# A change to a kernel

A Trainium2 kernel in raw Bass. Each change is traced through the code before it is run; then its result is given, and at the end why.

## The inputs

The reference program's inputs, by name, type and shape:

~~~text
x: float32 [32, 8, 256, 256]
L0_conv_W1: float32 [71, 32]
L0_conv_b1: float32 [32]
L0_conv_W2: float32 [32, 8]
L0_conv_b2: float32 [8]
L1_conv_fc0_w: float32 [4, 10, 4]
L1_conv_fc0_b: float32 [40]
L1_conv_w_w: float32 [4, 4, 10, 10]
L1_conv_w_b: float32 [4, 40]
L1_conv_sp_w1: float32 [4, 4, 10, 10, 12, 12, 2]
L1_conv_sp_w2: float32 [4, 4, 10, 10, 12, 12, 2]
L1_conv_betas: float32 [4, 4]
L1_conv_fc1_w: float32 [4, 128, 10]
L1_conv_fc1_b: float32 [512]
L1_conv_fc2_w: float32 [4, 2, 128]
L1_conv_fc2_b: float32 [8]
~~~

## The kernel

This version passes the check below. Parts that the changes do not touch are left out, as marked.

~~~python
from contextlib import ExitStack
import numpy as np
import concourse.bass as bass
from concourse import mybir
from concourse.alu_op_type import AluOpType as ALU
F32 = mybir.dt.float32
ACT = mybir.ActivationFunctionType
C, H, W = 8, 256, 256
HID = 32
G, SC, WID = 4, 2, 10
CH = G * WID
LAYERS = 4
KX, KY = 24, 12
MODES = 2 * KY
FF = 128
PIX = H * W
ROW2 = 2 * W
NQ = 16
UNITS = 8
CHUNKS = 8
NBLK = 3
CROWS = 64
YY = 22
XROWS = 264
PART = YY * W
SLOT = 4 * PART
PU = YY // 2
PIECES = ((0, 4), (4, 8), (8, 11))
BLOCKS = NBLK * G
EPS = 1e-5
SHRINK = 1.1
def block_rows():
    return np.array([[[CROWS * c + YY * k + y for y in range(YY)] for k in range(NBLK)] for c in range(4)])
def row_modes():
    return np.concatenate([np.arange(KX // 2), np.arange(-KX // 2, 0)])
def part_row(c, k, y):
    return CROWS * c + YY * k + y if k < NBLK and YY * k + y < CROWS else None
def row_table(rows):
    out = np.zeros((len(rows), 3, KX))
    for p, row in enumerate(rows):
        if row is not None:
            turn = 2 * np.pi / H * row * row_modes()
            out[p] = np.cos(turn), np.sin(turn), -np.sin(turn)
    return out
def fourier_tables():
    ky = np.arange(KY)
    row = 2 * np.pi / H * np.outer(np.arange(H), row_modes())
# ... lines 48 to 52 left out
    steps += [row_table([128 * j + 16 * (q // 4) + 4 * r + q % 4 if j < 2 else None for j, q in cell]) for r in range(4)]
    fwd_row = np.stack(steps, 1).reshape(128, -1)
    fwd_col = np.tile(np.concatenate([c, -s], 1).reshape(8, 32, 2 * KY).transpose(1, 0, 2), (4, 1, 1))
    rows = block_rows().reshape(-1) % H
    inv_row = np.zeros((128, 2, rows.size))
    weight = np.where(ky == 0, 1.0, 2.0)[:, None] / (H * W)
    inv_col = np.zeros((128, W))
    for r in range(4):
        inv_row[32 * r:32 * r + KX, 0] = np.cos(row[rows]).T
        inv_row[32 * r:32 * r + KX, 1] = np.sin(row[rows]).T
        inv_col[32 * r:32 * r + KY] = weight * c.T
        inv_col[32 * r + KY:32 * r + 2 * KY] = -weight * s.T
    f = lambda a: np.ascontiguousarray(a, np.float32)
    return f(fwd_row), f(fwd_col), f(inv_row), f(inv_col)
def grid_axes():
    return [np.linspace(0.0, 1.0, n, dtype=np.float32) for n in (H, W)]
def grid_rows():
    gx, gy = grid_axes()
    rows = np.zeros((20, PART))
    for c in range(4):
        rows[4 * c:4 * c + 3] = np.repeat(gx[np.minimum(block_rows()[c], H - 1)], W, axis=1)
        rows[4 * c + 3] = np.tile(gy, YY)
    return rows.astype(np.float32)
def grid_modes():
    gx, gy = (a.astype(np.float64) for a in grid_axes())
    modes = np.zeros((G, 32, 3, 2, KY, 2))
    for n, image in enumerate((np.outer(gx, np.ones(W)), np.outer(np.ones(H), gy), np.ones((H, W)))):
        f = np.fft.rfft2(image)[:, :KY]
        f = np.concatenate([f[:KX // 2], f[-KX // 2:]])
        modes[:, :KX, n, 0] = np.stack([f.real, -f.imag], -1)
        modes[:, :KX, n, 1] = np.stack([f.imag, f.real], -1)
    return modes.reshape(128, 3, 4 * KY).astype(np.float32)
def turn_columns():
    pick = np.zeros((4, 32, 4 + 3, KX), np.float32)
    for a in range(4):
        for n in [a, 4, 5 + a // 2]:
            pick[a, :KX, n] = np.eye(KX)
    return pick.reshape(128, 7 * KX)
def group_mean():
    g = (np.arange(128) % C) // SC
    to = np.stack([g, np.arange(128) // 32, np.arange(128) % 32 // (NBLK * SC)])
    return np.where(g[:, None, None] == to[None], G / 128.0, 0.0).astype(np.float32)
def split_signs():
    inside = np.ones((128, 7), np.float32)
    inside[128 - C:, 0] = 0.0
    inside[:, 1] = np.arange(128) % 32 < NBLK * C
    inside[:, 2] = 1.0 - inside[:, 1]
    inside[:, 3:] = 0.0
    for r in range(4):
        for n, k in enumerate(row_modes()):
            re, im = ((1, 0), (0, 1), (-1, 0), (0, -1))[k % 4]
            inside[32 * r + n, 3:] = re, im, -im, 1 - 2 * (k % 2)
    return inside
def kept(k, a, b):
    return min(2 * (b - a), min(YY, CROWS - YY * k) - 2 * a)
def program(nc, nb, x, conv1_w, conv1_b, conv2_w, conv2_b, lift_t, lift_b, lift_g, mix_w, mix_b, spec_w, betas,
            fc1_w, fc1_b, fc2_w, fc2_b, fwd_row, turn_id, fwd_col, inv_row, inv_col, grid, gridf, gmean, signs, out):
    with ExitStack() as ctx:
        def sb(name, shape, dt=F32):
            return ctx.enter_context(nc.sbuf_tensor(name, shape, dt))
        def sem(name):
            return ctx.enter_context(nc.semaphore(name))
        x1_d = nc.dram_tensor("x1_d", [C, XROWS, W], F32, kind="Internal")
        scr_d = nc.dram_tensor("scr_d", [2048], F32, kind="Internal")
# ... lines 117 to 119 left out
        WORK = 18432
        work = sb("work", [128, WORK])
# ... lines 122 to 136 left out
        F_AT, FX_AT, FS_AT = 12288, 1024, 1120
        fsb = work[:, F_AT:F_AT + 480].rearrange("p (c f) -> p c f", c=WID)
        ring = [work[:, 12800 + 480 * n:13280 + 480 * n] for n in range(4)]
        fx = work[:, FX_AT:FX_AT + 96].rearrange("p (c f) -> p c f", c=SC)
        fs = work[:, FS_AT:FS_AT + 48]
        prod = [work[:, 1536 + 480 * n:2016 + 480 * n] for n in range(2)]
        acc = work[:, 2560:3040]
        rot = work[:, 4096:7168].rearrange("p (t o c m) -> p t o c m", t=2, o=12, c=4)
        keep = sb("keep", [128, 960])
        accl = keep[:, 0:480]
        wl = keep[:, 480:960].rearrange("p (n f) -> p n f", n=SC)
# ... lines 148 to 152 left out
        mix13 = sb("mix13", [128, 2, 32]); mix2 = sb("mix2", [128, G, 32])
        power = sb("power", [128, 3])
        beta = sb("beta", [128, 12]); sp = sb("sp", [128, 12]); spt = sb("spt", [128, 12]); rsp = sb("rsp", [128, 12])
        fscale = sb("fscale", [128, LAYERS]); bias = sb("bias", [128, WID, LAYERS])
        biasn = sb("biasn", [128, LAYERS, 12]); fsc = sb("fsc", [128, 2, 3, WID])
        f1w = sb("f1w", [128, NBLK, G, FF]); f2w = sb("f2w", [128, NBLK, G, 32]); f2b = sb("f2b", [128, 1])
        rtab = sb("rtab", [128, 7, 3, KX]); sums = sb("sums", [128, 7, KX]); fcol = sb("fcol", [128, 8, 2 * KY])
        invr = sb("invr", [128, 2, NBLK * 4 * YY]); invc = sb("invc", [128, W])
        gm = sb("gm", [128, 3, 128]); inside = sb("inside", [128, 7]); flat = sb("flat", [128, 4 * KY])
        stats = sb("stats", [128, CHUNKS, 6]); mv = sb("mv", [128, 16])
        PS = ctx.enter_context(nc.psum_tensor("PS", [128, 8, 512], F32))
        gnps = [PS[:, 3, 0:6], PS[:, 7, 0:6]]
# ... lines 165 to 184 left out
        FFP = PU * BLOCKS - G
        OUTS = [16 * sum(1 for c in range(4) for k in range(NBLK) if kept(k, a, b) > 0) for a, b in PIECES]
        OUT = sum(OUTS)
        LOADED = 16 * NQ
        OPERANDS = 16 * (2 * NQ + 2)
        LIFTED = 16 * (4 + 4)
        X1_CH = XROWS * W
        TR = (LAYERS - 1) * PU
        PR = 1 + (LAYERS - 1) * WID
        WSP = 16 * 16
# ... lines 195 to 207 left out
        consts = [(c1b[:, :], conv1_b), (c2w[:, :], conv2_w), (c2b[:, :], conv2_b),
                  (liftt[:, CH - 16:32], lift_t[:, CH - 16:32]),
                  *[(liftt[:, k:CH - 16:NBLK], lift_t[:, C * k:C * k + C]) for k in range(NBLK)], (liftb, lift_b), (lg, lift_g), (gridm, gridf), (mixb, mix_b),
                  (mixw0, mix_w[:, 0, :]), (beta[:, :], betas), (f1b, fc1_b), (raw2, fc2_w), (f2b[:, :], fc2_b),
                  (rtab[:, :, :, :], fwd_row), (sums[:, :, :], turn_id), (fcol[:, :, :], fwd_col), (invr[:, :, :], inv_row),
                  (invc[:, :], inv_col), (gm[:, :, :], gmean), (inside[:, :], signs), (flat[:, :], gridf[:, 2, :])]
        conv_taps = [(r, par, dy, dx) for r in range(4) for par in range(2) for dy in range(3) for dx in range(3)
                     if (dy, dx) != (1, 1)]
        LOADS = 16 * (len(consts) + len(conv_taps) + 6 * BLOCKS + 4 * BLOCKS + G)
        SETUP_V = 5
# ... lines 218 to 220 left out
        def group_of(a, n):
            return (a + 4 * n) // WID
        def pixel_bank(lay, u):
            return 0 if u == PU - 1 and lay < LAYERS - 1 else 4 * ((u + 1) % 2)
        def inverse_banks(t, engine):
            first, count = 4 * (t % 2), 4 if t < 2 else 2
            return (first, first + count // 2) if engine == 0 else (first + count // 2, first + count)
        def inverse_part(t, engine):
            b0, b1 = inverse_banks(t, engine)
            o = 4 * t + b0 % 4
            return (bass.AP(gst, NBLK * YY * o, [[128 * YY, 128], [NBLK * YY, b1 - b0], [32 * YY, 4], [1, NBLK * YY]]),
                    bass.AP(PS, 512 * b0, [[4096, 128], [512, b1 - b0], [NBLK * YY, 4], [1, NBLK * YY]]))
        def fc_bank(p, r):
            return 4 * (p % 2) + r - 1 if r else 3
        def unit(u):
            return hmem[:, :].rearrange("p (s z) -> p s z", s=4)[:, :, u * ROW2:u * ROW2 + ROW2]
        block = ctx.enter_context(nc.Block())
        def combed(dram, start, rows, channel=PIX):
            return bass.AP(dram, start, [[W, rows], [channel, C], [1, W]])
        @block.sync
        def _(sp_):
            for dst, src in consts:
                sp_.dma_start(dst, src, allow_slow_non_contiguous=True).then_inc(s_w, 16)
            sp_.dma_start(wspec[:, :], spec_w[0, :, :]).then_inc(s_wsp, 16)
            sp_.wait_ge(s_set, 1)
# ... lines 246 to 250 left out
            sp_.wait_ge(s_set, 4)
            sp_.dma_start(bass.AP(scr_d, 0, [[1, NBLK * CH], [1, 1]]), mixb[:, 0:1]).then_inc(s_out0, 16)
            for n in range(LAYERS):
                sp_.dma_start(bass.AP(scr_d, 128 + 128 * n, [[1, 128], [1, 1]]), fscale[:, n:n + 1]).then_inc(s_out0, 16)
            for g in range(G):
                sp_.dma_start(bass.AP(scr_d, 640 + FF * g, [[1, FF], [1, 1]]), f1b[:, g:g + 1]).then_inc(s_out0, 16)
            sp_.wait_ge(s_out0, 16 * (1 + LAYERS + G))
            for g in range(G):
                sp_.dma_start(bias0[32 * g:32 * g + 1, :], bass.AP(scr_d, WID * g, [[WID, 1], [1, WID]])).then_inc(s_back, 16)
            for n in range(LAYERS):
                for g in range(G):
# ... lines 262 to 267 left out
            def load(i, n):
                kind, q = divmod(n, NQ)
                at, cols = i * (C * PIX), slice(q * W, q * W + W)
                if kind == 0:
                    sp_.dma_start(xt[:, cols], combed(x, at + NQ * q * W, NQ)).then_inc(s_x, 16)
                elif kind == 1 and q == 0:
                    sp_.dma_start(aboves[C:128, cols], combed(x, at, NQ - 1)).then_inc(s_cop, 16)
                elif kind == 1:
                    sp_.dma_start(aboves[:, cols], combed(x, at + (NQ * q - 1) * W, NQ)).then_inc(s_cop, 16)
                elif kind == 2 and q == NQ - 1:
                    sp_.dma_start(belows[0:128 - C, cols], combed(x, at + (NQ * q + 1) * W, NQ - 1)).then_inc(s_cop, 16)
                elif kind == 2:
                    sp_.dma_start(belows[:, cols], combed(x, at + (NQ * q + 1) * W, NQ)).then_inc(s_cop, 16)
                else:
                    p = 120 + 4 * q
                    sp_.dma_start(belows[p:p + 4, (NQ - 1) * W:NQ * W], grid[16:20, 0:W]).then_inc(s_cop, 16)
            PARTS = 3 * NQ + 2
            PACE = 6
            def image(i, following):
# ... lines 287 to 289 left out
                def part_of(t):
                    return max(0, t - 1) // 4
                def lift(c):
                    sp_.wait_ge(s_x1st[c], (i + 1) * (16 * sum(1 for t in range(NQ) if part_of(t) == c)))
                    sp_.dma_start(lifted[32 * c:32 * c + NBLK * C, :],
                                  bass.AP(x1_d, CROWS * c * W, [[X1_CH, C], [YY * W, NBLK], [1, PART]])).then_inc(s_lift, 16)
                for u in range(UNITS):
                    sp_.wait_ge(s_x1, i * UNITS + (u + 1 + HEAD_X1))
# ... lines 298 to 304 left out
                for l in range(1, LAYERS):
                    sp_.wait_ge(s_ot, i * 4 + l)
                    for a in range(4):
                        for g in range(G):
                            ns = [n for n in range(WID) if group_of(a, n) == g]
                            c = a + 4 * ns[0] - WID * g
                            sp_.dma_start(
                                wspec[32 * a:32 * a + 32, 240 * ns[0]:240 * ns[0] + 240 * len(ns)].rearrange(
                                    "p (n f) -> p n f", f=240),
                                spec_w[l, 32 * g:32 * g + 32, :].rearrange("p (c f) -> p c f", f=240)[
                                    :, c:c + 4 * len(ns) - 3:4, :]).then_inc(s_wsp, 16)
                def rows_of(dram, start, channel, c, k, a, n):
                    return bass.AP(dram, start + (CROWS * c + YY * k + 2 * a) * W, [[channel, C], [1, n * W]])
                def residual(q):
                    a, b = PIECES[q]
                    for c in range(4):
                        for k in range(NBLK):
                            p, n = 32 * c + C * k, kept(k, a, b)
                            if n > 0:
                                sp_.dma_start(xo[q % 2][p:p + C, 0:n * W], rows_of(x1_d, 0, X1_CH, c, k, a, n)).then_inc(s_xr[q % 2], 16)
                def store(q):
                    a, b = PIECES[q]
                    sp_.wait_ge(s_fo, i * PU + (b + HEAD_FO))
                    for c in range(4):
                        for k in range(NBLK):
                            p, n = 32 * c + C * k, kept(k, a, b)
                            if n > 0:
                                sp_.dma_start(rows_of(out, i * (C * PIX), PIX, c, k, a, n), xo[q % 2][p:p + C, 0:n * W]
                                              ).then_inc(s_out, 16)
# ... lines 334 to 348 left out
            for g in range(G):
                sp_.dma_start(bass.AP(scr_d, 1152 + 40 * g, [[40, 1], [1, 40]]),
                              bias[32 * g:32 * g + 1, :, :].rearrange("p o l -> p (o l)")).then_inc(s_bo, 16)
            sp_.dma_start(bass.AP(x1_d, PIX, [[X1_CH, C], [1, X1_CH - PIX]]), lifted[0:C, 0:X1_CH - PIX]).then_inc(s_pad, 16)
            for n in range(PARTS):
                load(0, n)
            sp_.wait_ge(s_bo, 16 * G)
            for t in range(4):
                many = 3 if t < 2 else 2
                for l in range(LAYERS):
                    for g in range(G):
                        sp_.dma_start(biasn[32 * t:32 * t + 1, l, 3 * g:3 * g + many],
                                      bass.AP(scr_d, 1152 + 40 * g + LAYERS * t + l, [[1, 1], [16, many]]),
                                      allow_slow_non_contiguous=True).then_inc(s_bi, 16)
            sp_.wait_ge(s_pad, 16)
            if nb > 1:
# ... lines 365 to 369 left out
        def _(pe):
            pe.wait_ge(s_w, LOADS)
            pe.wait_ge(s_set, 1)
            for c in range(4):
                nc.tensor.matmul(PS[32 * c:32 * c + 32, 0, 0:NBLK * CH], liftt, mixw0, start=True, stop=True,
                                 tile_position=(0, 32 * c))
            nc.tensor.matmul(PS[0:NBLK * CH, 1, 0:1], mixw0, liftb, start=True, stop=True).then_inc(s_set0, 1)
            pe.wait_ge(s_set, SETUP_V)
            pe.sem_inc(s_mm2, HEAD_MM2)
            def group_sum(n, r, at):
                pe.wait_ge(s_stin, at + (r + 1))
                for layout in range(3):
                    mm = nc.tensor.matmul(gnps[n][:, 2 * layout + r:2 * layout + r + 1], gm[:, layout, :], mv[:, 3 * r:3 * r + 1],
                                          start=True, stop=True)
                mm.then_inc(s_stps, 1)
            for r in range(2):
                group_sum(0, r, 0)
            with pe.Fori(0, nb) as i:
                pe.wait_ge(s_fo, i * PU + HEAD_FO)
                def conv1(u):
# ... lines 390 to 393 left out
                    for dx in (1, 0, 2):
                        lo, hi = max(0, 1 - dx), min(W, W + 1 - dx)
                        for t, rows in enumerate((above, below)):
                            for r in range(4):
                                to = PS[64 * t:64 * t + 64, bank + r, :].rearrange("p (y x) -> p y x", x=W)
                                mm = nc.tensor.matmul(to[:, :, lo:hi], c1w[32 * r:32 * r + 32, dx, :],
                                                      rows[32 * r:32 * r + 32, 2 * u:2 * u + 2, lo + dx - 1:hi + dx - 1],
                                                      start=dx == 1, stop=dx == 2, tile_position=(32 * r, 64 * t))
                    mm.then_inc(s_mm1, 1)
                def conv2(u):
                    pe.wait_ge(s_relu, (i * UNITS + u + 1) * 2)
                    for r in range(4):
                        mm = nc.tensor.matmul(PS[32 * r:32 * r + 32, 4 * (u % 2), :], c2w[:, :],
                                              hid[u % 2][:, r * 512:r * 512 + 512], start=True, stop=True,
                                              tile_position=(0, 32 * r))
                    mm.then_inc(s_mm2, 1)
                conv1(0)
                for u in range(UNITS):
# ... lines 412 to 416 left out
                for b in range(8):
                    for j in range(2):
                        for r in range(4):
                            mm = nc.tensor.matmul(PS[32 * j:32 * j + 24, r, 0:256], fcol[32 * r:32 * r + 32, b, :],
                                                  turnx[32 * r:32 * r + 32, 8 * j:8 * j + 8, b, :],
                                                  start=b == 0, stop=b == 7, tile_position=(32 * r, 32 * j))
                mm.then_inc(s_x0, 1)
                group_sum(1, 0, i * 4 + 2)
                pe.wait_ge(s_ft, i * 7 + 1)
                pe.sem_inc(s_bank, 1)
                turned_x = rows_x.rearrange("p (c r f) -> p c r f", c=C, r=4)
                for r in range(4):
                    for t, (src, dst) in enumerate(((slice(0, 24), slice(0, 24)), (slice(12, 24), slice(0, 12)),
                                                    (slice(0, 12), slice(12, 24)))):
                        for g in range(G):
                            to = PS[32 * g:32 * g + KX, 5, 0:48].rearrange("p (c f) -> p c f", c=SC)
                            mm = nc.tensor.matmul(to[:, :, dst], rtab[0:64, 3 + r, t, :],
                                                  turned_x[0:64, 2 * g:2 * g + 2, r, src],
                                                  start=(r, t) == (0, 0), stop=(r, t) == (3, 2), tile_position=(0, 32 * g),
                                                  skip_group_check=True)
                mm.then_inc(s_f, 1)
                group_sum(1, 1, i * 4 + 2)
                def summed(weights, bank, t, g, terms, first, last):
                    many = 3 if t < 2 else 2
                    to = PS[32 * t:32 * t + KX, bank, 72 * g:72 * g + 24 * many].rearrange("p (o r k) -> p r o k", o=many, r=2)
                    by = terms.rearrange("p (r o k s) -> p r o k s", r=2, o=WID, s=2)
                    for s in range(2):
                        mm = nc.tensor.matmul(to, weights, by[:, :, t:WID:4, :, s], start=first and s == 0, stop=last and s == 1,
                                              tile_position=(0, 32 * t), skip_group_check=True)
                    return mm
                def inverse_rows(lay):
                    n = (i * 4 + lay) * 3
                    pe.wait_ge(s_ot, i * 4 + lay + 1)
                    pe.sem_inc(s_bank, 1)
                    for t in range(3):
                        bank, count = 4 * (t % 2), 4 if t < 2 else 2
                        if t == 2:
                            pe.wait_ge(s_gA, n + 1)
                            pe.wait_ge(s_gD, n + 1)
                            pe.sem_inc(s_bank, 1)
                        for g in range(G):
                            for cs in range(2):
                                for a in range(count):
                                    if lay % 2:
                                        mm = nc.tensor.matmul(PS[32 * g:32 * g + MODES, bank + a, 0:4 * NBLK * YY],
                                                              rot[32 * a:32 * a + KX, cs, 3 * g + t, 0, 0:MODES],
                                                              invr[32 * a:32 * a + KX, cs, :], start=cs == 0, stop=cs == 1,
                                                              tile_position=(32 * a, 32 * g))
                                    else:
                                        mm = nc.tensor.matmul(PS[:, bank + a, NBLK * YY * g:NBLK * YY * g + NBLK * YY],
                                                              rot[32 * a:32 * a + KX, cs, 3 * g + t, :, :].rearrange(
                                                                  "p c m -> p (c m)"),
                                                              invr[32 * a:32 * a + KX, cs, 0:NBLK * YY], start=cs == 0,
                                                              stop=cs == 1, tile_position=(32 * a, 0), skip_group_check=True)
                        mm.then_inc(s_g, 1)
                def columns(lay, last):
                    n = i * 6 + 2 * lay
                    pe.wait_ge(s_tr, i * TR + lay * PU + (PU if last else UNITS))
                    if last:
                        pe.wait_ge(s_ft, i * 7 + 2 * lay + 2)
                    else:
                        pe.wait_ge(s_hrow, i * (4 * PU) + (lay * PU + 9))
                    pe.sem_inc(s_bank, 1)
                    many, yy = (3, 2) if last else (4, 4)
                    for b in range(8):
                        for j in range(many):
                            for r in range(4):
                                part = singles[j] if last else pairs[j]
                                to = PS[32 * j:32 * j + 24, 4 + r, 0:128 * yy].rearrange("p (s k y) -> p s y k", s=4, y=yy)
                                mm = nc.tensor.matmul(to, fcol[32 * r:32 * r + 32, b, :],
                                                      part[32 * r:32 * r + 32, :, :, b, :], start=b == 0, stop=b == 7,
                                                      tile_position=(32 * r, 32 * j))
                    mm.then_inc(s_col, 1)
                def rows(lay, last):
                    pe.wait_ge(s_ft, i * 7 + 2 * lay + (3 if last else 2))
                    if not last:
                        pe.wait_ge(s_hrow, i * (4 * PU) + (lay * PU + PU))
                    pe.sem_inc(s_bank, 1)
                    high = 96 if last else 128
                    for step in ((2,) if last else (0, 1)):
                        for t, (src, dst) in enumerate(((slice(0, 24), slice(0, 24)), (slice(12, 24), slice(0, 12)),
                                                        (slice(0, 12), slice(12, 24)))):
                            for a in range(4):
                                to = PS[32 * a:32 * a + KX, 0, 0:240].rearrange("p (n f) -> p n f", n=WID)
                                if last:
                                    by = rows_b.rearrange("p (c f) -> p c f", c=CH)[0:96, a:CH:4, src]
                                else:
                                    by = rows_a.rearrange("p (c h f) -> p c h f", c=CH, h=2)[:, a:CH:4, step, src]
                                mm = nc.tensor.matmul(to[:, :, dst], rtab[0:high, step, t, :], by, start=(step, t) == (0, 0),
                                                      stop=(step, t) == (2, 2), tile_position=(0, 32 * a), skip_group_check=True)
                    if last:
                        mm.then_inc(s_f, 1)
                def mode_sums(l):
                    done = i * PR + (1 + (l - 1) * WID)
                    for n in range(WID):
                        pe.wait_ge(s_pr, done + (n + 1))
                        for g in sorted({group_of(0, n), group_of(3, n)}):
                            strips = [a for a in range(4) if group_of(a, n) == g]
                            weights = sums[:, 4 if len(strips) == 4 else 5 + strips[0] // 2, :]
                            first = n == 0 or group_of(0, n - 1) < g and group_of(3, n - 1) < g
                            last = n == WID - 1 or group_of(0, n + 1) > g
                            for t in range(4):
                                mm = summed(weights, 1, t, g, ring[n % 4], first, last)
                        mm.then_inc(s_sum, 1)
                def pixels(lay):
                    for u in range(PU):
                        at = pixel_bank(lay, u)
                        if u >= 2:
                            before = u if at != pixel_bank(lay, u - 2) else u - 1
                            pe.wait_ge(s_hrow, i * (4 * PU) + (lay * PU + before))
                            if lay == LAYERS - 1:
                                pe.wait_ge(s_hlast, i * PU + before)
                        if u == 0:
                            pe.wait_ge(s_gA, (i * 4 + lay) * 3 + 2)
                            pe.wait_ge(s_gD, (i * 4 + lay) * 3 + 2)
                        if lay == 0 and u in (0, 4):
                            pe.wait_ge(s_lnorm, i * 2 + 1 + u // 4)
                        pe.sem_inc(s_bank, 1)
                        for s in range(4):
                            for r in range(4):
                                if lay == 0:
                                    w, src = compw[32 * r:32 * r + 28, s, :], lifted[32 * r:32 * r + 28, u * ROW2:u * ROW2 + ROW2]
                                else:
                                    src = hmem[32 * r:32 * r + 30, s * PART + u * ROW2:s * PART + u * ROW2 + ROW2]
                                    w = mix13[32 * r:32 * r + 30, lay // 2, :]
                                if lay == 2:
                                    w = mix2[32 * r:32 * r + 30, s, :]
                                nc.tensor.matmul(PS[32 * s:32 * s + 32, at + r, :], w, src, start=True, stop=True,
                                                 tile_position=(32 * r, 32 * s))
                        if u == 0:
                            pe.wait_ge(s_gA, (i * 4 + lay) * 3 + 3)
                            pe.wait_ge(s_gD, (i * 4 + lay) * 3 + 3)
                            pe.sem_inc(s_bank, 1)
                        for y in range(2):
                            for r in range(4):
                                mm = nc.tensor.matmul(PS[:, at + r, y * W:y * W + W],
                                                      gst[32 * r:32 * r + MODES, :, :, 2 * u + y].rearrange("p s o -> p (s o)"),
                                                      invc[32 * r:32 * r + MODES, :], start=False, stop=True,
                                                      tile_position=(32 * r, 0), skip_group_check=True)
                        mm.then_inc(s_row, 1)
                        if u == 9 and lay < LAYERS - 1:
                            columns(lay, False)
                    if lay < LAYERS - 1:
                        rows(lay, False)
                        columns(lay, True)
                        rows(lay, True)
                pe.wait_ge(s_pr, i * PR + 1)
                for t in range(4):
                    for g in range(G):
                        mm = summed(sums[:, g, :], 6, t, g, acc, True, True)
                mm.then_inc(s_sum, 1)
                for lay in range(LAYERS):
                    if lay:
# ... lines 570 to 572 left out
                def fc1(p):
                    u, kg = divmod(p, BLOCKS)
                    k, g = divmod(kg, G)
                    for r in range(4):
                        mm = nc.tensor.matmul(PS[:, fc_bank(p, r), :], f1w[32 * r:32 * r + 31, k, g, :],
                                              hmem[32 * r:32 * r + 31, g * PART + u * ROW2:g * PART + u * ROW2 + ROW2],
                                              start=True, stop=True, tile_position=(32 * r, 0))
                        if r in (0, 3):
                            mm.then_inc(s_fc1, 1)
                def fc2(p):
                    u, kg = divmod(p, BLOCKS)
# ... lines 584 to 592 left out
                    if final:
                        mm.then_inc(s_fc2, 1)
                pe.wait_ge(s_hrow, (i + 1) * (4 * PU))
                pe.wait_ge(s_hlast, (i + 1) * PU)
# ... lines 597 to 635 left out
            def inverse_kept(i, lay):
                for t in range(3):
                    act_.wait_ge(s_g, (i * 4 + lay) * 3 + (t + 1))
                    dst, src = inverse_part(t, 0)
                    nc.scalar.activation(dst, src, ACT.Identity).then_inc(s_gA, 1)
# ... lines 641 to 672 left out
        def _(dve):
            V = nc.vector
            def products(dst, w, f):
                return V.tensor_tensor(dst.rearrange("p (r o f) -> p r o f", r=2, o=WID),
                                       w.rearrange("p (o f) -> p o f", o=WID).unsqueeze(1).to_broadcast([128, 2, WID, MODES]),
                                       f.rearrange("p (r f) -> p r f", r=2).unsqueeze(2).to_broadcast([128, 2, WID, MODES]),
                                       ALU.mult)
            def setup_mix(c):
                products(setup_prod[c % 2] if c else setup_acc, wspec[:, c * 240:c * 240 + 240], setup_f[:, c, :])
                V.drain()
                if c:
                    V.tensor_tensor(setup_acc, setup_acc, setup_prod[c % 2], ALU.add)
                    V.drain()
# ... lines 686 to 688 left out
            V.memset(gst[:, :, :, :], 0.0)
            V.memset(shifted, 0.0)
            V.memset(acts, 0.0)
            V.memset(biasn[:, :, :], 0.0)
            V.memset(power[:, :], -0.5)
            V.memset(mv[:, :], 1.0)
            V.memset(c1w[:, :, :], 0.0)
# ... lines 696 to 783 left out
            def centred(n, at):
                V.tensor_copy(mean, gnps[n][:, 0:1])
                V.drain()
                V.tensor_tensor(mv[:, 4:5], mv[:, 0:1], mean, ALU.subtract)
                V.drain()
                V.tensor_tensor(mv[:, 5:6], mv[:, 4:5], mv[:, 4:5], ALU.mult)
                V.drain()
                V.tensor_tensor(mv[:, 3:4], mv[:, 5:6], mv[:, 1:2], ALU.add)
                V.drain().then_inc(s_stin, 1)
            def x_stats(image):
                dve.wait_ge(s_x, image * LOADED + LOADED)
                for c in range(CHUNKS):
                    V.bn_stats(stats[:, c, :], xt[:, c * 512:c * 512 + 512])
                V.drain()
            def operands(image, at, nth):
                V.bn_aggr(mv[:, 0:2], stats[:, :, :].rearrange("p a b -> p (a b)"))
                V.drain().then_inc(s_stin, 1)
                dve.wait_ge(s_stps, at + 1)
                centred(0, at)
                dve.wait_ge(s_stps, at + 2)
                V.tensor_scalar(variances, gnps[0][:, 1:6:2], EPS, None, ALU.add)
                V.drain().then_inc(s_var, 1)
                dve.wait_ge(s_rstd, nth + 1)
                for u in range(UNITS):
                    operand_rows(image, u)
# ... lines 809 to 821 left out
            def conv_result(i, u):
                dve.wait_ge(s_mm2, i * UNITS + u + (HEAD_MM2 + 1))
                cols = slice(u * 512, u * 512 + 512)
                V.scalar_tensor_tensor(xt[:, cols], PS[:, 4 * (u % 2), :], c2b[:, 0:1], xt[:, cols], ALU.add, ALU.add)
                V.drain().then_inc(s_x1, 1)
                V.transpose(acts[:, cols], xt[:, cols]).then_inc(s_t0, 1)
                V.bn_stats(stats[:, u, :], xt[:, cols])
            def first_modes(i):
# ... lines 830 to 832 left out
                dve.wait_ge(s_x0, i + 1)
                V.transpose(rows_x[0:64, :], bass.AP(PS, 0, [[4096, 64], [1, C], [512, 4], [8, 32]])).then_inc(s_ft, 1)
                dve.wait_ge(s_stps, at + 1)
                centred(1, at)
# ... lines 837 to 861 left out
                V.drain()
                V.scalar_tensor_tensor(acc, prod[1], spectral_rstd, acc, ALU.mult, ALU.add)
                V.drain().then_inc(s_pr, 1)
            def mixed(lay, bank):
                V.tensor_copy(rot[:, 0, :, 0, 0:MODES], PS[:, bank, 0:12 * MODES].rearrange("p (o m) -> p o m", o=12))
                V.drain()
                V.tensor_tensor(rot[:, 0, :, 0, 0], rot[:, 0, :, 0, 0], biasn[:, lay, :], ALU.add)
                V.tensor_scalar(rot[:, 1, :, 0, 0:KY], rot[:, 0, :, 0, KY:MODES], -1.0, None, ALU.mult)
                V.drain()
                V.tensor_copy(rot[:, 1, :, 0, KY:MODES], rot[:, 0, :, 0, 0:KY])
                V.drain()
                if lay % 2 == 0:
                    V.tensor_scalar(rot[:, :, :, 1, 0:MODES], rot[:, :, :, 0, 0:MODES], inside[:, 3:4], None, ALU.mult)
                    V.drain()
                    V.scalar_tensor_tensor(rot[:, 0, :, 1, 0:MODES], rot[:, 1, :, 0, 0:MODES], inside[:, 4:5],
                                           rot[:, 0, :, 1, 0:MODES], ALU.mult, ALU.add)
                    V.scalar_tensor_tensor(rot[:, 1, :, 1, 0:MODES], rot[:, 0, :, 0, 0:MODES], inside[:, 5:6],
                                           rot[:, 1, :, 1, 0:MODES], ALU.mult, ALU.add)
                    V.drain()
                    V.tensor_scalar(rot[:, :, :, 2:4, 0:MODES], rot[:, :, :, 0:2, 0:MODES], inside[:, 6:7], None, ALU.mult)
                    V.drain()
                dve.sem_inc(s_ot, 1)
            def inverse_kept(i, lay):
                for t in range(3):
                    dve.wait_ge(s_g, (i * 4 + lay) * 3 + (t + 1))
                    dst, src = inverse_part(t, 1)
                    V.tensor_copy(dst, src).then_inc(s_gD, 1)
            def turn(i, lay, u):
                dve.wait_ge(s_hrow, i * (4 * PU) + (lay * PU + u + 1))
                to = pairs[u // 2][:, :, 2 * (u % 2):2 * (u % 2) + 2] if u < UNITS else singles[u - UNITS]
                V.transpose(to, unit(u)).then_inc(s_tr, 1)
            def turned_rows(lay, last):
                yy, high, part = (2, 96, rows_b) if last else (4, 128, rows_a)
                size = 320 if last else 640
                for g in range(G):
                    if lay % 2:
                        src = bass.AP(PS, 4 * 512 + 32 * yy * g, [[4096, high], [3 * yy, WID], [512, 4], [1, 4 * yy]])
                    else:
                        src = bass.AP(PS, (4 + g) * 512, [[4096, high], [3 * yy, WID], [32 * yy, 4], [1, 4 * yy]])
                    V.transpose(part[0:high, size * g:size * g + size], src)
                V.drain().then_inc(s_ft, 1)
            def next_modes(i, l):
# ... lines 904 to 913 left out
                for n in range(WID):
                    if n >= 4:
                        dve.wait_ge(s_sum, done + (n - 3))
                    products(ring[n % 4], wspec[:, n * 240:n * 240 + 240], fsb[:, n, :]).then_inc(s_pr, 1)
                dve.wait_ge(s_sum, done + WID)
            x_stats(0)
            operands(0, 0, 0)
            dve.wait_ge(s_bi, 16 * 4 * LAYERS * G)
            with dve.Fori(0, nb) as i:
# ... lines 923 to 945 left out
                for q, (a, b) in enumerate(PIECES):
                    dve.wait_ge(s_xr[q % 2], i * sum(OUTS[q % 2::2]) + sum(OUTS[q % 2:q + 1:2]))
                    for u in range(a, b):
                        dve.wait_ge(s_fc2, i * PU + (u + 1))
                        rows = xo[q % 2][:, (u - a) * ROW2:(u - a) * ROW2 + ROW2]
                        V.scalar_tensor_tensor(rows, PS[:, 7, :], f2b[:, 0:1], rows, ALU.add, ALU.add).then_inc(s_fo, 1)
                        if u == 5:
                            x_stats(i + 1)
# ... lines 954 to 956 left out
        def _(pool):
            def spread_of(nth):
                pool.wait_ge(s_var, nth + 1)
                nc.gpsimd.tensor_tensor(rstds, variances, power[:, :], ALU.pow).then_inc(s_rstd, 1)
            spread_of(0)
            with pool.Fori(0, nb) as i:
                for n in range(2):
                    spread_of(i * 2 + (n + 1))
def layouts(x, L0_conv_W1, L0_conv_b1, L0_conv_W2, L0_conv_b2, L1_conv_fc0_w, L1_conv_fc0_b, L1_conv_w_w, L1_conv_w_b,
# ... lines 966 to 995 left out
    betas[:NBLK * CH, 0:4] = np.tile(np.repeat(be, WID, axis=1), (1, NBLK)).T
# ... lines 997 to 1004 left out
    fwd_row, fwd_col, inv_row, inv_col = fourier_tables()
    return {
        "x": np.asarray(x), "conv1_w": conv1_w.reshape(128, 64), "conv1_b": np.tile(b1, 4)[:, None],
        "conv2_w": conv2_w.reshape(128, 32), "conv2_b": np.tile(b2, 16)[:, None],
        "lift_t": lift_t.reshape(NBLK * CH, 128), "lift_g": lift_g.reshape(128, SC + 3, WID),
        "lift_b": np.tile(np.asarray(L1_conv_fc0_b), NBLK)[:, None],
        "mix_w": mix_w.reshape(NBLK * CH, LAYERS, NBLK * CH), "mix_b": np.tile(np.asarray(L1_conv_w_b), (1, NBLK)).T,
        "spec_w": spec_w.reshape(LAYERS, 128, -1), "betas": betas, "fc1_w": fc1_w.reshape(3 * CH, G * FF),
        "fc1_b": np.asarray(L1_conv_fc1_b).reshape(G, FF).T, "fc2_w": fc2_w.reshape(FF, G, 32),
        "fc2_b": np.tile(np.asarray(L1_conv_fc2_b), 16)[:, None], "fwd_row": fwd_row, "turn_id": turn_columns(),
# ... lines 1015 to 1018 left out
def kernel(**inputs):
# ... lines 1020 to 1023 left out
    args = {k[3:]: nc.dram_tensor(k, a.shape, mybir.dt.from_np(a.dtype), kind="ExternalInput")
            for k, a in arrays.items()}
    nb = arrays["in_x"].shape[0]
    out = nc.dram_tensor("out_x", arrays["in_x"].shape, F32, kind="ExternalOutput")
# ... lines 1028 to 1032 left out
~~~

## The check

Each version is built for the chip and then run in the instruction-level simulator with its race detector on. The run must end, and the outputs must be finite and agree with the reference within bounds. A version can fail by a data race, a semaphore race, a deadlock, NaN or inf, wrong values, a read of memory that it has not written, or a refusal by the build. The simulator fills memory that was never written with NaN and refuses most reads of bytes that still belong to an earlier tile.

## Change 1, to the kernel above

~~~diff
--- before.py
+++ after.py
@@ -54,12 +54,11 @@
     fwd_row = np.stack(steps, 1).reshape(128, -1)
     fwd_col = np.tile(np.concatenate([c, -s], 1).reshape(8, 32, 2 * KY).transpose(1, 0, 2), (4, 1, 1))
     rows = block_rows().reshape(-1) % H
-    inv_row = np.zeros((128, 2, rows.size))
+    inv_row = np.zeros((128, rows.size))
     weight = np.where(ky == 0, 1.0, 2.0)[:, None] / (H * W)
     inv_col = np.zeros((128, W))
     for r in range(4):
-        inv_row[32 * r:32 * r + KX, 0] = np.cos(row[rows]).T
-        inv_row[32 * r:32 * r + KX, 1] = np.sin(row[rows]).T
+        inv_row[32 * r:32 * r + KX] = (np.cos, np.sin)[r % 2](row[rows]).T
         inv_col[32 * r:32 * r + KY] = weight * c.T
         inv_col[32 * r + KY:32 * r + 2 * KY] = -weight * s.T
     f = lambda a: np.ascontiguousarray(a, np.float32)
@@ -83,11 +82,12 @@
         modes[:, :KX, n, 1] = np.stack([f.imag, f.real], -1)
     return modes.reshape(128, 3, 4 * KY).astype(np.float32)
 def turn_columns():
-    pick = np.zeros((4, 32, 4 + 3, KX), np.float32)
+    pick = np.zeros((4, 32, 2, 4 + 3, 32), np.float32)
     for a in range(4):
         for n in [a, 4, 5 + a // 2]:
-            pick[a, :KX, n] = np.eye(KX)
-    return pick.reshape(128, 7 * KX)
+            pick[a, :KX, 0, n, :KX] = np.eye(KX)
+            pick[a, :KX, 1, n, :KX] = -np.eye(KX)
+    return pick.reshape(128, 2 * 7 * 32)
 def group_mean():
     g = (np.arange(128) % C) // SC
     to = np.stack([g, np.arange(128) // 32, np.arange(128) % 32 // (NBLK * SC)])
@@ -141,7 +141,7 @@
         fs = work[:, FS_AT:FS_AT + 48]
         prod = [work[:, 1536 + 480 * n:2016 + 480 * n] for n in range(2)]
         acc = work[:, 2560:3040]
-        rot = work[:, 4096:7168].rearrange("p (t o c m) -> p t o c m", t=2, o=12, c=4)
+        rot = work[:, 4096:6656].rearrange("p (n c m) -> p n c m", n=CH // 2, c=4)
         keep = sb("keep", [128, 960])
         accl = keep[:, 0:480]
         wl = keep[:, 480:960].rearrange("p (n f) -> p n f", n=SC)
@@ -154,10 +154,10 @@
         power = sb("power", [128, 3])
         beta = sb("beta", [128, 12]); sp = sb("sp", [128, 12]); spt = sb("spt", [128, 12]); rsp = sb("rsp", [128, 12])
         fscale = sb("fscale", [128, LAYERS]); bias = sb("bias", [128, WID, LAYERS])
-        biasn = sb("biasn", [128, LAYERS, 12]); fsc = sb("fsc", [128, 2, 3, WID])
+        biasn = sb("biasn", [128, LAYERS, CH // 2, 2]); fsc = sb("fsc", [128, 2, 3, WID])
         f1w = sb("f1w", [128, NBLK, G, FF]); f2w = sb("f2w", [128, NBLK, G, 32]); f2b = sb("f2b", [128, 1])
-        rtab = sb("rtab", [128, 7, 3, KX]); sums = sb("sums", [128, 7, KX]); fcol = sb("fcol", [128, 8, 2 * KY])
-        invr = sb("invr", [128, 2, NBLK * 4 * YY]); invc = sb("invc", [128, W])
+        rtab = sb("rtab", [128, 7, 3, KX]); sums = sb("sums", [128, 2, 7, 32]); fcol = sb("fcol", [128, 8, 2 * KY])
+        invr = sb("invr", [128, NBLK * 4 * YY]); invc = sb("invc", [128, W])
         gm = sb("gm", [128, 3, 128]); inside = sb("inside", [128, 7]); flat = sb("flat", [128, 4 * KY])
         stats = sb("stats", [128, CHUNKS, 6]); mv = sb("mv", [128, 16])
         PS = ctx.enter_context(nc.psum_tensor("PS", [128, 8, 512], F32))
@@ -209,7 +209,7 @@
                   (liftt[:, CH - 16:32], lift_t[:, CH - 16:32]),
                   *[(liftt[:, k:CH - 16:NBLK], lift_t[:, C * k:C * k + C]) for k in range(NBLK)], (liftb, lift_b), (lg, lift_g), (gridm, gridf), (mixb, mix_b),
                   (mixw0, mix_w[:, 0, :]), (beta[:, :], betas), (f1b, fc1_b), (raw2, fc2_w), (f2b[:, :], fc2_b),
-                  (rtab[:, :, :, :], fwd_row), (sums[:, :, :], turn_id), (fcol[:, :, :], fwd_col), (invr[:, :, :], inv_row),
+                  (rtab[:, :, :, :], fwd_row), (sums[:, :, :, :], turn_id), (fcol[:, :, :], fwd_col), (invr[:, :], inv_row),
                   (invc[:, :], inv_col), (gm[:, :, :], gmean), (inside[:, :], signs), (flat[:, :], gridf[:, 2, :])]
         conv_taps = [(r, par, dy, dx) for r in range(4) for par in range(2) for dy in range(3) for dx in range(3)
                      if (dy, dx) != (1, 1)]
@@ -354,11 +354,10 @@
                 load(0, n)
             sp_.wait_ge(s_bo, 16 * G)
             for t in range(4):
-                many = 3 if t < 2 else 2
                 for l in range(LAYERS):
                     for g in range(G):
-                        sp_.dma_start(biasn[32 * t:32 * t + 1, l, 3 * g:3 * g + many],
-                                      bass.AP(scr_d, 1152 + 40 * g + LAYERS * t + l, [[1, 1], [16, many]]),
+                        sp_.dma_start(biasn[32 * t:32 * t + 1, l, 5 * g:5 * g + 5, t % 2],
+                                      bass.AP(scr_d, 1152 + 40 * g + LAYERS * (t // 2) + l, [[1, 1], [2 * LAYERS, 5]]),
                                       allow_slow_non_contiguous=True).then_inc(s_bi, 16)
             sp_.wait_ge(s_pad, 16)
             if nb > 1:
@@ -436,13 +435,18 @@
                                                   skip_group_check=True)
                 mm.then_inc(s_f, 1)
                 group_sum(1, 1, i * 4 + 2)
-                def summed(weights, bank, t, g, terms, first, last):
-                    many = 3 if t < 2 else 2
-                    to = PS[32 * t:32 * t + KX, bank, 72 * g:72 * g + 24 * many].rearrange("p (o r k) -> p r o k", o=many, r=2)
+                def summed(bank, g, pick, terms, first, last):
+                    to = PS[:, bank, 120 * g:120 * g + 120].rearrange("p (o r k) -> p r o k", o=5, r=2)
                     by = terms.rearrange("p (r o k s) -> p r o k s", r=2, o=WID, s=2)
                     for s in range(2):
-                        mm = nc.tensor.matmul(to, weights, by[:, :, t:WID:4, :, s], start=first and s == 0, stop=last and s == 1,
-                                              tile_position=(0, 32 * t), skip_group_check=True)
+                        begin, end = first and s == 0, last and s == 1
+                        for t in range(2):
+                            nc.tensor.matmul(to[64 * t:64 * t + 32], sums[:, 0, pick, :], by[:, :, t:WID:2, :, s], start=begin,
+                                             stop=end, tile_position=(0, 64 * t), skip_group_check=True)
+                            for r in range(2):
+                                mm = nc.tensor.matmul(to[64 * t + 32:64 * t + 64, 1 - r], sums[:, r, pick, :],
+                                                      by[:, r, t:WID:2, :, s], start=begin and r == 0, stop=end and r == 1,
+                                                      tile_position=(0, 64 * t + 32), skip_group_check=True)
                     return mm
                 def inverse_rows(lay):
                     n = (i * 4 + lay) * 3
@@ -455,19 +459,17 @@
                             pe.wait_ge(s_gD, n + 1)
                             pe.sem_inc(s_bank, 1)
                         for g in range(G):
-                            for cs in range(2):
-                                for a in range(count):
-                                    if lay % 2:
-                                        mm = nc.tensor.matmul(PS[32 * g:32 * g + MODES, bank + a, 0:4 * NBLK * YY],
-                                                              rot[32 * a:32 * a + KX, cs, 3 * g + t, 0, 0:MODES],
-                                                              invr[32 * a:32 * a + KX, cs, :], start=cs == 0, stop=cs == 1,
-                                                              tile_position=(32 * a, 32 * g))
-                                    else:
-                                        mm = nc.tensor.matmul(PS[:, bank + a, NBLK * YY * g:NBLK * YY * g + NBLK * YY],
-                                                              rot[32 * a:32 * a + KX, cs, 3 * g + t, :, :].rearrange(
-                                                                  "p c m -> p (c m)"),
-                                                              invr[32 * a:32 * a + KX, cs, 0:NBLK * YY], start=cs == 0,
-                                                              stop=cs == 1, tile_position=(32 * a, 0), skip_group_check=True)
+                            for a in range(count):
+                                p, n = 64 * (a % 2), 5 * g + 2 * t + a // 2
+                                if lay % 2:
+                                    mm = nc.tensor.matmul(PS[32 * g:32 * g + MODES, bank + a, 0:4 * NBLK * YY],
+                                                          rot[p:p + 32 + KX, n, 0, 0:MODES], invr[p:p + 32 + KX, :], start=True,
+                                                          stop=True, tile_position=(p, 32 * g))
+                                else:
+                                    mm = nc.tensor.matmul(PS[:, bank + a, NBLK * YY * g:NBLK * YY * g + NBLK * YY],
+                                                          rot[p:p + 32 + KX, n, :, :].rearrange("p c m -> p (c m)"),
+                                                          invr[p:p + 32 + KX, 0:NBLK * YY], start=True, stop=True,
+                                                          tile_position=(p, 0), skip_group_check=True)
                         mm.then_inc(s_g, 1)
                 def columns(lay, last):
                     n = i * 6 + 2 * lay
@@ -512,11 +514,10 @@
                         pe.wait_ge(s_pr, done + (n + 1))
                         for g in sorted({group_of(0, n), group_of(3, n)}):
                             strips = [a for a in range(4) if group_of(a, n) == g]
-                            weights = sums[:, 4 if len(strips) == 4 else 5 + strips[0] // 2, :]
+                            pick = 4 if len(strips) == 4 else 5 + strips[0] // 2
                             first = n == 0 or group_of(0, n - 1) < g and group_of(3, n - 1) < g
                             last = n == WID - 1 or group_of(0, n + 1) > g
-                            for t in range(4):
-                                mm = summed(weights, 1, t, g, ring[n % 4], first, last)
+                            mm = summed(1, g, pick, ring[n % 4], first, last)
                         mm.then_inc(s_sum, 1)
                 def pixels(lay):
                     for u in range(PU):
@@ -561,9 +562,8 @@
                         columns(lay, True)
                         rows(lay, True)
                 pe.wait_ge(s_pr, i * PR + 1)
-                for t in range(4):
-                    for g in range(G):
-                        mm = summed(sums[:, g, :], 6, t, g, acc, True, True)
+                for g in range(G):
+                    mm = summed(6, g, g, acc, True, True)
                 mm.then_inc(s_sum, 1)
                 for lay in range(LAYERS):
                     if lay:
@@ -689,7 +689,7 @@
             V.memset(gst[:, :, :, :], 0.0)
             V.memset(shifted, 0.0)
             V.memset(acts, 0.0)
-            V.memset(biasn[:, :, :], 0.0)
+            V.memset(biasn[:, :, :, :], 0.0)
             V.memset(power[:, :], -0.5)
             V.memset(mv[:, :], 1.0)
             V.memset(c1w[:, :, :], 0.0)
@@ -863,22 +863,19 @@
                 V.scalar_tensor_tensor(acc, prod[1], spectral_rstd, acc, ALU.mult, ALU.add)
                 V.drain().then_inc(s_pr, 1)
             def mixed(lay, bank):
-                V.tensor_copy(rot[:, 0, :, 0, 0:MODES], PS[:, bank, 0:12 * MODES].rearrange("p (o m) -> p o m", o=12))
-                V.drain()
-                V.tensor_tensor(rot[:, 0, :, 0, 0], rot[:, 0, :, 0, 0], biasn[:, lay, :], ALU.add)
-                V.tensor_scalar(rot[:, 1, :, 0, 0:KY], rot[:, 0, :, 0, KY:MODES], -1.0, None, ALU.mult)
-                V.drain()
-                V.tensor_copy(rot[:, 1, :, 0, KY:MODES], rot[:, 0, :, 0, 0:KY])
+                V.tensor_copy(rot[:, :, 0, 0:MODES], PS[:, bank, 0:CH // 2 * MODES].rearrange("p (n m) -> p n m", n=CH // 2))
+                V.drain()
+                V.tensor_tensor(rot[:, :, 0, 0:MODES:KY], rot[:, :, 0, 0:MODES:KY], biasn[:, lay, :, :], ALU.add)
                 V.drain()
                 if lay % 2 == 0:
-                    V.tensor_scalar(rot[:, :, :, 1, 0:MODES], rot[:, :, :, 0, 0:MODES], inside[:, 3:4], None, ALU.mult)
+                    V.tensor_scalar(rot[:, :, 1, 0:MODES], rot[:, :, 0, 0:MODES], inside[:, 3:4], None, ALU.mult)
                     V.drain()
-                    V.scalar_tensor_tensor(rot[:, 0, :, 1, 0:MODES], rot[:, 1, :, 0, 0:MODES], inside[:, 4:5],
-                                           rot[:, 0, :, 1, 0:MODES], ALU.mult, ALU.add)
-                    V.scalar_tensor_tensor(rot[:, 1, :, 1, 0:MODES], rot[:, 0, :, 0, 0:MODES], inside[:, 5:6],
-                                           rot[:, 1, :, 1, 0:MODES], ALU.mult, ALU.add)
+                    V.scalar_tensor_tensor(rot[:, :, 1, 0:KY], rot[:, :, 0, KY:MODES], inside[:, 5:6], rot[:, :, 1, 0:KY],
+                                           ALU.mult, ALU.add)
+                    V.scalar_tensor_tensor(rot[:, :, 1, KY:MODES], rot[:, :, 0, 0:KY], inside[:, 4:5], rot[:, :, 1, KY:MODES],
+                                           ALU.mult, ALU.add)
                     V.drain()
-                    V.tensor_scalar(rot[:, :, :, 2:4, 0:MODES], rot[:, :, :, 0:2, 0:MODES], inside[:, 6:7], None, ALU.mult)
+                    V.tensor_scalar(rot[:, :, 2:4, 0:MODES], rot[:, :, 0:2, 0:MODES], inside[:, 6:7], None, ALU.mult)
                     V.drain()
                 dve.sem_inc(s_ot, 1)
             def inverse_kept(i, lay):
~~~

### Trace

1. The diff, hunk by hunk.
 - `fourier_tables`: `inv_row` becomes [128, 264], strips 0 and 2 cos, strips 1 and 3 sin.
 - `turn_columns`: [128, 2, 7, 32], plane 0 the identity, plane 1 its negative, columns 24 to 31 zero.
 - `rot`: 20 x 4 x 32 in `work[:, 4096:6656]`.
 - `biasn` [128, 4, 20, 2]; `sums` [128, 2, 7, 32]; `invr` [128, 264].
 - `consts`: two destinations re-indexed.
 - `biasn` loads: five elements each, slot `t % 2`, semaphore `s_bi`.
 - `summed`: new signature, 120 columns per group, all four strips, banks 6 and 1.
 - `inverse_rows`: one matmul with K = 56 per (g, a); `p, n` assigned in the inner loop.
 - `mode_sums` and the layer-0 call: `pick` passed instead of weights, no `t` loop.
 - The `biasn` memset is re-indexed.
 - `mixed`: 20 rows, no negate and copy, bias on two columns, rotation by column halves.

2. Tables and loads. `rows.size` is 4·3·22 = 264, so `invr[:, :]` and `inv_row` agree. `turn_id` has 2·7·32 = 448 columns, matching `sums`. The count of entries in `consts` is unchanged, so `LOADS` stands.

3. Bias loads. There are still 4·4·4 DMAs at 16 each, and the Vector queue waits `s_bi` at `16 * 4 * LAYERS * G`. The source offset is `40g + 4(t // 2) + l` with step 8, so element j is channel 2j + t//2. Strips 0 and 2 put it in slot 0 (column 0), strips 1 and 3 in slot 1 (column 12). Does that match the data of an odd strip? It does if the real part sits in the second half there, which step 4 settles.

4. `summed`. Columns 120g to 120g+119 split as 5·2·12; four groups use 480 of 512 columns, so one bank holds them. For an even strip, one matmul with M = 32 writes both halves. For an odd strip, r = 0 writes half 1 with `+I` and r = 1 writes half 0 with `-I`, giving [-im, re]. That is the old plane 1 (`-1.0` times the second half, then a copy of the first), so the bias slot agrees.
 Is the r = 1 matmul safe without a start? By the Trainium skill's PSUM page, a start clears the bits of the whole bank in the quadrants written, and a matmul without it overwrites where a bit is clear. The r = 0, s = 0 matmul starts in that same quadrant, so r = 1, s = 0 overwrites and both s = 1 matmuls add. Closed.

5. Group order in `mode_sums`. n = 2 covers channels 8 to 11: g = 0 runs with last true (`group_of(0, 3)` is 1), then g = 1 runs with first true. n = 4 ends g = 1, n = 5 starts g = 2, n = 7 does g = 2 then g = 3, and n = 9 ends g = 3. No group is still open when another starts, so clearing the bits loses no partial sum.

6. `mixed`. Copying 20·24 = 480 columns fills half c = 0 of `rot`. Rotation on an even strip [A, B]: first half re·A + (-im)·B, with column 5; second half re·B + im·A, with column 4. On an odd strip [-B, A] the same form gives -re·B - im·A and re·A - im·B, the old plane 1. Drains separate the bias add, the multiply, the two accumulating operations and the last multiply. The two accumulating operations write disjoint halves of c = 1 and read c = 0. Values agree with the old ones.

7. Operands of the inverse matmul. Partitions p to p+55 cover a cos strip, eight gap rows and a sin strip. The gap rows of `rot` receive zeros from the padded columns of `sums`, `biasn` is memset there, and `invr` is zero there, so they add nothing. Channel: j = 2t + a//2 and strip pair a%2 give 2j + a%2 = 4t + a, as `inverse_part` expects. Columns 24 to 31 of each 32 stay unwritten by `mixed`, but they lie at the same addresses as gaps of the old `rot`, and their results land on PSUM rows that the `gst[32 * r:32 * r + MODES]` reads exclude. Row tiles 0 and 64 write different banks, since bank + a fixes a%2.

8. Names inside `inverse_rows`. The function begins with `n = (i * 4 + lay) * 3`. The new inner line is `p, n = 64 * (a % 2), 5 * g + 2 * t + a // 2`. Is `n` read again afterwards? It is: in the `t == 2` branch stand `pe.wait_ge(s_gA, n + 1)` and `pe.wait_ge(s_gD, n + 1)`. The g loop is a plain Python loop in the same function, so it rebinds the same local name.
 - t = 0: the last trip is g = 3, a = 3, so n = 15 + 0 + 1 = 16.
 - t = 1: the last trip is g = 3, a = 3, so n = 15 + 2 + 1 = 18.
 - t = 2: the waits are emitted as `s_gA` >= 19 and `s_gD` >= 19.
 The intended value for image 0, layer 0 was 0 + 1 = 1.

9. Can 19 be reached? On the other side, `inverse_kept` on the Scalar queue waits `s_g` >= `(i * 4 + lay) * 3 + (t + 1)` and then adds 1 to `s_gA`; the Vector queue does likewise for `s_gD`. At image 0, layer 0, the tensor queue has raised `s_g` to 2 (t = 0 and t = 1). So `s_gA` and `s_gD` each reach 2, and the copies for t = 2 wait for `s_g` = 3, which only the tensor queue can give, after the wait for 19.
 Might a head start be added to `s_gA` in a line left out? `pixels` waits `s_gA` at `(i * 4 + lay) * 3 + 2` for the second copy, which implies a count from zero. The call of `inverse_rows` lies among the left-out lines 570 to 572, but `pixels(0)` needs its copies, so layer 0 of image 0 must run it.

10. Anything earlier? Through the first `summed` into bank 6, `mixed`, and t = 0 and t = 1, the steps above found nothing unordered or illegal. The space growth is 280 - 264 + 112 = 128 floats per partition, 512 bytes, which is small.

11. Weighing. The arithmetic and layout of the change hold. One fault is certain on every schedule: the reused name `n` turns the wait before t = 2 into 19 when at most 2 can have arrived, so the tensor, scalar and vector queues wait on each other in the first layer of the first image. The forecast is a deadlock.

Verdict before the run: it deadlocks (chance of passing: 3 in 100).

### Result

The version deadlocked.

~~~text
DeadlockException: Deadlock detected!
simulate(): machine quiescent with 8 timeline(s) still parked — deadlock:
  Core 0: PE waits for ACT, ACT waits for PE.
  The program has branches, so an instruction said to be still to come may never run.
  Core 0: PE is stuck at I-1877 (EventSemaphore, just before kernel.py:469): inverse_rows_kept_scalar (Sem139) is 2 and must be >= 19. ACT I-6722 (Activation, kernel.py:640) adds 1 on each pass of its loop, and ACT is stuck in that loop at I-6730; 11 more instructions would add to it.
  Core 0: ACT is stuck at I-6730 (Activation, kernel.py:640): inverse_rows (Sem138) is 2 and must be >= 3. PE I-1858 (Matmult, kernel.py:469) adds 1 on each pass of its loop, and PE is stuck in that loop at I-1877; 11 more instructions would add to it.
  Core 0: PL is stuck at I-8949 (TensorTensor, kernel.py:957): variance (Sem109) is 2 and must be >= 3. DVE I-8328 (Drain, just before kernel.py:842) adds 1 on each pass of its loop, and DVE is stuck in that loop at I-8382; 1 more instruction would add to it.
  Core 0: DVE is stuck at I-8382 (TensorCopy, kernel.py:885): inverse_rows (Sem138) is 2 and must be >= 3. PE I-1858 (Matmult, kernel.py:469) adds 1 on each pass of its loop, and PE is stuck in that loop at I-1877; 11 more instructions would add to it.
  Core 0: SP is stuck at I-408 (DMACopy, kernel.py:311): modes_mixed (Sem137) is 1 and must be >= 2. DVE I-8367 (Drain, just before kernel
~~~

## Trying a fix

Steps 8 and 9 found this fault: the inner `p, n = ...` leaves n at 18, hence PE's wait for Sem139 >= 19 with 2 arrived, while ACT and DVE wait for Sem138 >= 3. The channel row needs its own name, leaving the wait base alone.

~~~diff
--- before.py
+++ after.py
@@ -461,12 +461,12 @@
                         for g in range(G):
                             for a in range(count):
-                                p, n = 64 * (a % 2), 5 * g + 2 * t + a // 2
+                                p, o = 64 * (a % 2), 5 * g + 2 * t + a // 2
                                 if lay % 2:
                                     mm = nc.tensor.matmul(PS[32 * g:32 * g + MODES, bank + a, 0:4 * NBLK * YY],
-                                                          rot[p:p + 32 + KX, n, 0, 0:MODES], invr[p:p + 32 + KX, :], start=True,
+                                                          rot[p:p + 32 + KX, o, 0, 0:MODES], invr[p:p + 32 + KX, :], start=True,
                                                           stop=True, tile_position=(p, 32 * g))
                                 else:
                                     mm = nc.tensor.matmul(PS[:, bank + a, NBLK * YY * g:NBLK * YY * g + NBLK * YY],
-                                                          rot[p:p + 32 + KX, n, :, :].rearrange("p c m -> p (c m)"),
+                                                          rot[p:p + 32 + KX, o, :, :].rearrange("p c m -> p (c m)"),
                                                           invr[p:p + 32 + KX, 0:NBLK * YY], start=True, stop=True,
                                                           tile_position=(p, 0), skip_group_check=True)
~~~

With the row index in `o`, `n` stays `(i * 4 + lay) * 3`, so both waits before t = 2 ask for the first copy, which has arrived. The rows and operands stay the same, and no count or space changes. The remaining risk is a second fault behind the first: t = 2, the odd layers and `mode_sums` into bank 1 had not run. Their index and bank arithmetic holds, so a pass is likely. Chance of passing: 90 in 100.

The patched version passed the check.

The pass confirms that the reused name was the fault that stopped the run, and that t = 2, the odd layers and `mode_sums` into bank 1 end with outputs within the bounds; the patched version was not run on a chip. The patch cures the fault: it changes no wait line, adds no order and keeps the whole change.

## Why change 1 failed

The rule comes from the code: a plain Python loop shares its function's names, and a wait threshold is computed from them while the program is being built. Before the change the inner loops wrote `3 * g + t` in place and assigned nothing to `n`. A chip would hang too: the threshold is built into the program, and the Trainium skill's page on debugging hangs lists unsatisfiable semaphore waits as a cause.

The trace in hindsight. Step 8 decided it, by finding the later readers of `n`; step 9 closed the cycle by counting arrivals, and both hold. Step 6 misnames one thing: c = 0 is one of the four slots of `rot`, not a half of it; nothing rests on that. Step 9 depends on the call of `inverse_rows`, which it places among left-out lines, and infers the zero start of `s_gA` from `pixels`; the message's count agrees. The failing run stopped before t = 2, so it tests nothing after that point. The pass of the patched version supports, in the simulator, steps 3 to 7 on the bias slots, the `+I` and `-I` sums, the rotation and the 56-row operands.

To carry over. When a change assigns a new loop-local index inside a Python loop that emits instructions, check whether the enclosing function reads that name afterwards, in a wait threshold or in an operand, and compute the value it then has, after the last trip.
